# A change to a kernel

A Trainium2 kernel in Tile for eight cores. Each change is traced through the code before it is run; then its result is given, and at the end why.

## The inputs

From the reference program:

~~~python
kernel_name = 'mk_macaron_d1_jaxref_r4_f051a0'
~~~

The reference program's inputs, by name, type and shape, before any split over the cores:

~~~text
L0_attn_x: bfloat16 [1, 2048, 512]
L0_attn_wq: bfloat16 [512, 512]
L0_attn_wk: bfloat16 [512, 128]
L0_attn_wv: bfloat16 [512, 128]
L0_attn_wo: bfloat16 [512, 512]
L0_ffn_router_w: bfloat16 [8, 512]
L0_ffn_w1: bfloat16 [8, 512, 256]
L0_ffn_w2: bfloat16 [8, 512, 256]
L0_ffn_w3: bfloat16 [8, 256, 512]
~~~

## The kernel

This version passes the check below.

~~~python
import math
import ml_dtypes
import numpy as np
from concourse import bass, mybir
F = mybir.dt.float32
B = mybir.dt.bfloat16
AF = mybir.ActivationFunctionType
AL = mybir.AluOpType
ENG = mybir.EngineType
T, D, QH, KVH, HD, G = 2048, 512, 16, 4, 32, 4
NE, DFF = 8, 256
NC_ = 8
TOK = T // NC_
P = 128
GROUPS = [list(range(8))]
EPS = 1e-5
def input_shard_spec():
    return {}
def _tables():
    freqs = 1.0 / 10000.0 ** (np.arange(0, HD, 2, dtype=np.float32) / HD)
    t = np.arange(T, dtype=np.float32)
    ang = t[:, None] * freqs[None, :]
    cos = np.tile(np.cos(ang), (1, 2))
    sin = np.tile(np.sin(ang), (1, 2))
    cs = np.zeros((NC_, P, 2 * TOK + 16), np.float32)
    for c in range(NC_):
        tok = 8 * np.arange(TOK) + c
        cs[c, :, :TOK] = np.tile(cos[tok].T, (4, 1))
        cs[c, :, TOK:2 * TOK] = np.tile(sin[tok].T, (4, 1))
        p = np.arange(P)
        tk = 8 * (p % 16) + p // 16
        tq = 8 * np.arange(16) + c
        cs[c, :, 2 * TOK:] = (tk[:, None] <= tq[None, :])
    rot = np.zeros((P, 2 * P), np.float32)
    rot[:, :P] = np.eye(P)
    for g in range(4):
        for d in range(16):
            rot[g * 32 + d + 16, P + g * 32 + d] = -1.0
            rot[g * 32 + d, P + g * 32 + d + 16] = 1.0
    bf = ml_dtypes.bfloat16
    return cs.astype(bf), rot.astype(bf)
def kernel(tc, ins, outs):
    nc = tc.nc
    out = outs[0]
    x = ins["L0_attn_x"]
    cs_np, rot_np = _tables()
    cs_d = nc.inline_tensor(cs_np, name="rope_mask_tables")
    rot_d = nc.inline_tensor(rot_np, name="rot_ident")
    pid = nc.sync.partition_id()
    from contextlib import ExitStack
    with ExitStack() as es:
        cst = es.enter_context(tc.sbuf_pool(name="cst", bufs=1))
        wk_ = es.enter_context(tc.sbuf_pool(name="wrk", bufs=2))
        ps = es.enter_context(tc.psum_pool(name="ps", bufs=1))
        xr = x[0].rearrange("(j r) d -> r j d", r=NC_)
        xin = [cst.tile([P, D], B, name=f"xin{t}") for t in range(2)]
        w1 = [cst.tile([P, 4, DFF], B, name=f"w1_{e}") for e in range(NE)]
        w2 = [cst.tile([P, 4, DFF], B, name=f"w2_{e}") for e in range(NE)]
        w3 = [cst.tile([P, 2, D], B, name=f"w3_{e}") for e in range(NE)]
        src = [(w1, "L0_ffn_w1"), (w2, "L0_ffn_w2"), (w3, "L0_ffn_w3")]
        def load_w(eng, i, e):
            tl, nm = src[i]
            eng.dma_start(out=tl[e][:], in_=ins[nm][e].rearrange("(k p) f -> p k f", p=P))
        ri = cst.tile([P, 2 * P], B, name="ri")
        rw = cst.tile([NE, D], B, name="rw")
        load_w(nc.scalar, 0, 0)
        nc.scalar.dma_start(out=ri[:], in_=rot_d[:, :])
        nc.scalar.dma_start(out=rw[:], in_=ins["L0_ffn_router_w"][:, :])
        for t in range(2):
            nc.sync.dma_start(out=xin[t][:], in_=xr[bass.ds(pid, 1), t * P:(t + 1) * P, :].rearrange("o p d -> (o p) d"))
        load_w(nc.sync, 1, 0)
        load_w(nc.sync, 2, 0)
        for e in range(1, NE):
            for i in range(3):
                load_w(nc.sync, i, e)
        wk = cst.tile([P, 4, P], B, name="wk")
        nc.sync.dma_start(out=wk[:], in_=ins["L0_attn_wk"].rearrange("(p k) f -> p k f", p=P))
        wv = cst.tile([P, 4, P], B, name="wv")
        nc.sync.dma_start(out=wv[:], in_=ins["L0_attn_wv"].rearrange("(p k) f -> p k f", p=P))
        cs = cst.tile([P, 2 * TOK + 16], B, name="cs")
        nc.sync.dma_start(out=cs[:], in_=cs_d[bass.ds(pid, 1), :, :].rearrange("o p d -> (o p) d"))
        wq = cst.tile([P, 4, D], B, name="wq")
        nc.sync.dma_start(out=wq[:], in_=ins["L0_attn_wq"].rearrange("(p k) f -> p k f", p=P))
        wo = cst.tile([P, 4, D], B, name="wo")
        nc.sync.dma_start(out=wo[:], in_=ins["L0_attn_wo"].rearrange("(k p) f -> p k f", p=P))
        es.enter_context(tc.manual_schedule(engines={ENG.PE, ENG.Activation, ENG.DVE, ENG.Pool}))
        ident = ri[:, 0:P]
        rotm = ri[:, P:2 * P]
        mtile = lambda name, shape=(P, 512), dt=F: ps.tile(list(shape), dt, name=name, tag="m", bufs=2)
        nhalf = cst.tile([P, 1], F, name="nhalf")
        nc.gpsimd.memset(nhalf[:], -0.5)
        t8 = []
        for t in range(2):
            q_ = cst.tile([P, 8], F, name=f"t8_{t}")
            nc.vector.memset(q_[:], 3.0e38)
            t8.append(q_)
        KT = [cst.tile([P, 8, NC_, 16], B, name=f"KT{t}") for t in range(2)]
        VA = [cst.tile([P, 8, KVH * (HD + 1)], B, name=f"VA{t}") for t in range(2)]
        ev = [cst.tile([P, NC_, D], B, name=f"ev{t}") for t in range(2)]
        cc = es.enter_context(tc.collective(
            replica_groups=GROUPS, shared_outs=[a[:] for a in KT + VA + ev], sems=4))
        scopy, vcopy = nc.scalar.copy, nc.vector.tensor_copy
        def ln_stats(src):
            st = wk_.tile([P, 6], F, name="st", tag="st")
            mv = wk_.tile([P, 2], F, name="mv", tag="mv")
            ve = wk_.tile([P, 1], F, name="ve", tag="ve")
            rs = wk_.tile([P, 1], F, name="rs", tag="rs")
            nc.vector.bn_stats(st[:], src)
            nc.vector.bn_aggr(mv[:], st[:])
            nc.vector.tensor_scalar_add(ve[:], mv[:, 1:2], EPS)
            nc.gpsimd.tensor_tensor(rs[:], ve[:], nhalf[:], op=AL.pow)
            return src, mv, rs
        def ln_norm(st):
            src, mv, rs = st
            xn = wk_.tile([P, D], B, name="xn", tag="xn")
            nc.vector.tensor_scalar(xn[:], src, mv[:, 0:1], rs[:], op0=AL.subtract, op1=AL.mult)
            return xn
        def transpose_to(dst, xn, eng, strided=False):
            tp = mtile("tp", (P, 4, P), B)
            for k in range(4):
                nc.tensor.transpose(tp[:, k, :], xn[:, k::4] if strided else xn[:, k * P:(k + 1) * P], ident)
            eng(dst, tp[:])
        def router_logits(t, xnT):
            lg = mtile("lg", (P, NE))
            for k in range(4):
                nc.tensor.matmul(lg[:], xnT[:, k, :], rwT[:, k, :], start=(k == 0), stop=(k == 3))
            l = wk_.tile([P, NE], F, name="l", tag="l")
            nc.vector.tensor_copy(l[:], lg[:])
            return l
        def router_weights(t, l):
            m8 = wk_.tile([P, 8], F, name="m8", tag="m8")
            nc.vector.max(m8[:], l[:])
            mid = wk_.tile([P, 1], F, name="mid", tag="mid")
            nc.vector.tensor_scalar(mid[:], m8[:, 0:1], m8[:, 1:2], -0.5, op0=AL.add, op1=AL.mult)
            th = wk_.tile([P, NE], F, name="th", tag="th")
            nc.scalar.activation(th[:], l[:], AF.Tanh, bias=mid[:], scale=1.0)
            nc.vector.tensor_copy(t8[t][:, 0:2], m8[:, 0:2])
            r = wk_.tile([P, NE], F, name="r", tag="r")
            nc.vector.match_replace(r[:], t8[t][:], l[:], -3.0e38)
            sel = wk_.tile([P, NE], F, name="sel", tag="sel")
            nc.vector.tensor_tensor(sel[:], r[:], l[:], op=AL.not_equal)
            c0 = wk_.tile([P, NE], F, name="c0", tag="c0")
            nc.vector.scalar_tensor_tensor(c0[:], th[:], 1.0, sel[:], op0=AL.add, op1=AL.mult)
            c = wk_.tile([P, NE], B, name="c", tag="c")
            nc.vector.tensor_scalar(c[:], c0[:], 0.25, None, op0=AL.mult)
            return c
        def router_bcast(c, cb, eng):
            for h in range(2):
                cp = mtile("cp", (P, 4, P))
                for e in range(4):
                    nc.tensor.matmul(cp[:, e, :], c[:, 4 * h + e:4 * h + e + 1].to_broadcast([P, P]), ident, start=True, stop=True)
                eng(cb[:, 4 * h:4 * h + 4, :], cp[:])
        done = {}
        class Expert:
            def __init__(self, e, xnT, cb, n, tag):
                self.e, self.xnT, self.cb, self.n = e, xnT, cb, n
                self.gv = ps.tile([P, 2, 2, n], F, name="gv", tag=tag, bufs=2)
            def mms(self, i, w):
                for f in range(2):
                    for k in range(4):
                        nc.tensor.matmul(self.gv[:, i, f, :], w[:, k, f * P:(f + 1) * P], self.xnT[:, k, :], start=(k == 0), stop=(k == 3))
            def project(self):
                n = self.n
                self.mms(0, w1[self.e])
                self.mms(1, w2[self.e])
                th = wk_.tile([P, 2, n], F, name="fth", tag=f"fth{n}")
                nc.scalar.activation(th[:], self.gv[:, 0], AF.Tanh, scale=0.5)
                self.u = wk_.tile([P, 2, n], B, name="fu", tag=f"fu{n}")
                nc.vector.scalar_tensor_tensor(self.u[:], th[:], 1.0, self.gv[:, 0], op0=AL.add, op1=AL.mult)
                return self
            def combine(self):
                n = self.n
                uc = wk_.tile([P, 2, n], B, name="fuc", tag=f"fuc{n}")
                nc.vector.tensor_mul(uc[:], self.u[:], self.cb.unsqueeze(1).to_broadcast([P, 2, n]))
                self.h = wk_.tile([P, 2, n], B, name="fh", tag=f"fh{n}", bufs=10 if n == P else 5)
                nc.vector.scalar_tensor_tensor(self.h[:], uc[:], 0.5, self.gv[:, 1], op0=AL.mult, op1=AL.mult)
                return self
            def all(self):
                return self.project().combine()
            def down(self, acc, o=0):
                e, i = self.e, done.setdefault(id(acc), [0, acc])
                for f in range(2):
                    nc.tensor.matmul(acc[:], self.h[:, f, o:o + P], w3[e][:, f, :], start=(i[0] == 0 and f == 0), stop=(i[0] == NE - 1 and f == 1))
                i[0] += 1
        def ptile(name, tag, bufs=2):
            return ps.tile([P, D], F, name=name, tag=tag, bufs=bufs)
        xnTj = cst.tile([P, 4, 2, P], B, name="xnTj")
        cbj = cst.tile([P, NE, 2, P], B, name="cbj")
        st = [ln_stats(xin[t][:]) for t in range(2)]
        xn = [ln_norm(s_) for s_ in st]
        rwT = cst.tile([P, 4, NE], B, name="rwT")
        rps = mtile("rps", (P, 4, NE), B)
        for k in range(4):
            nc.tensor.transpose(rps[:, k, :], rw[:, k * P:(k + 1) * P], ri[0:NE, 0:NE])
        nc.scalar.copy(rwT[:], rps[:])
        for t in range(2):
            transpose_to(xnTj[:, :, t, :], xn[t], scopy)
        pd = []
        for kb in range(8):
            t_ = cst.tile([P, 4, 4, P], B, name=f"pd{kb}")
            if kb:
                nc.gpsimd.memset(t_[:, :, :, 0:16 * kb], 0.0)
            pd.append(t_)
        vb = [cst.tile([P, KVH, HD + 1], B, name=f"vb{t}") for t in range(2)]
        for t in range(2):
            nc.gpsimd.memset(vb[t][:], 1.0)
        acc1 = [ptile(f"acc1{t}", "o") for t in range(2)]
        x1 = [cst.tile([P, D], F, name=f"x1_{t}") for t in range(2)]
        xnT2 = [cst.tile([P, 4, P], B, name=f"xnT2_{t}") for t in range(2)]
        NJ = 4
        xj = xnTj[:].rearrange("p k t n -> p k (t n)")
        ls = [router_logits(t, xnTj[:, :, t, :]) for t in range(2)]
        cw = [router_weights(t, ls[t]) for t in range(2)]
        joint = [Expert(e, xj, cbj[:, e].rearrange("p t n -> p (t n)"), 2 * P, "s").project() for e in range(2)]
        for t in range(2):
            router_bcast(cw[t], cbj[:, :, t, :], scopy)
        for ex in joint:
            ex.combine()
        for e in range(2, NJ):
            joint.append(Expert(e, xj, cbj[:, e].rearrange("p t n -> p (t n)"), 2 * P, "s").all())
            joint[e - 2].down(acc1[0])
        def solo(e, t):
            return Expert(e, xnTj[:, :, t, :], cbj[:, e, t, :], P, "s")
        def ln2_stats(t):
            nc.vector.tensor_add(x1[t][:], acc1[t][:], xin[t][:])
            return ln_norm(ln_stats(x1[t][:]))
        pend = [joint[-2], joint[-1]]
        for i, e in enumerate(range(NJ, NE)):
            pend.append(solo(e, 0).all())
            pend.pop(0).down(acc1[0])
            if i < 2:
                joint[i].down(acc1[1], P)
        b = [solo(NJ, 1).all()]
        pend.pop(0).down(acc1[0])
        pend.pop(0).down(acc1[0])
        wkr = cst.tile([P, 4, KVH, 2, HD // 2], B, name="wkr")
        wkv = wk[:].rearrange("p k (g i d) -> p k g i d", g=4, i=2)
        for k in range(4):
            nc.gpsimd.tensor_scalar_mul(wkr[:, k, :, 0, :], wkv[:, k, :, 1, :], -1.0)
            nc.gpsimd.tensor_copy(wkr[:, k, :, 1, :], wkv[:, k, :, 0, :])
        xnA = ln2_stats(0)
        wqp = cst.tile([P, 4, 4, KVH, HD], B, name="wqp")
        for k in range(4):
            nc.vector.tensor_copy(wqp[:, k, :, :, :], wq[:, k, :].rearrange("p (g h d) -> p h g d", g=4, h=4))
        kT = [cst.tile([P, P], B, name=f"kT{t}") for t in range(2)]
        qT = [cst.tile([P, 4, P], B, name=f"qT{t}") for t in range(2)]
        def cos_sin(t):
            return cs[:, t * P:(t + 1) * P], cs[:, TOK + t * P:TOK + (t + 1) * P]
        def kv(t):
            X = xnT2[t]
            cosb, sinb = cos_sin(t)
            pk = ps.tile([P, 3, P], F, name="pk", tag="m", bufs=2)
            for i in range(3):
                for k in range(4):
                    if i == 2:
                        nc.tensor.matmul(pk[:, 2, :], X[:, k, :], wv[:, k, :], start=(k == 0), stop=(k == 3))
                    else:
                        w = wk[:, k, :] if i == 0 else wkr[:, k].rearrange("p g i d -> p (g i d)")
                        nc.tensor.matmul(pk[:, i, :], w, X[:, k, :], start=(k == 0), stop=(k == 3))
            ka = wk_.tile([P, P], F, name="ka", tag="ka")
            kb_ = wk_.tile([P, P], F, name="kb", tag="kb")
            nc.scalar.copy(vb[t][:, :, 0:HD], pk[:, 2, :].rearrange("p (g d) -> p g d", g=4))
            nc.vector.tensor_mul(ka[:], pk[:, 0, :], cosb)
            nc.vector.tensor_mul(kb_[:], pk[:, 1, :], sinb)
            nc.vector.tensor_add(kT[t][:], ka[:], kb_[:])
            n = cc.remote_dma_broadcast_einops(KT[t][:], kT[t][:], remote_sem=cc.sems[t], repeat="R p (k j) -> S p k R j", sizes={"k": 8})
            n += cc.remote_dma_broadcast_einops(VA[t][:], vb[t][:].rearrange("p g d -> p (g d)"), remote_sem=cc.sems[t], repeat="R (k j) f -> S (R j) k f", sizes={"k": 8})
            cc.wait_inc(cc.sems[t], n, acquire=[KT[t][:], VA[t][:]])
        def q_proj(t, eng):
            X = xnT2[t]
            pq = ps.tile([P, 4, P], F, name="pq", tag="m", bufs=2)
            for h in range(4):
                for k in range(4):
                    nc.tensor.matmul(pq[:, h, :], wqp[:, k, h].rearrange("p g d -> p (g d)"), X[:, k, :], start=(k == 0), stop=(k == 3))
            qb = wk_.tile([P, 4, P], B, name="qb", tag="qb")
            eng(qb[:], pq[:])
            return qb
        def q_rope(t, qb):
            cosb, sinb = cos_sin(t)
            pr = ps.tile([P, 4, P], F, name="pr", tag="m", bufs=2)
            nc.tensor.matmul(pr[:], rotm, qb[:], start=True, stop=True)
            a = wk_.tile([P, 4, P], B, name="ra", tag="ra")
            b_ = wk_.tile([P, 4, P], B, name="rb", tag="rb")
            nc.vector.tensor_mul(a[:], qb[:], cosb.unsqueeze(1).to_broadcast([P, 4, P]))
            nc.vector.tensor_mul(b_[:], pr[:], sinb.unsqueeze(1).to_broadcast([P, 4, P]))
            nc.vector.tensor_add(qT[t][:], a[:], b_[:])
        b.append(solo(NJ + 1, 1).all())
        joint[2].down(acc1[1], P)
        b.append(solo(NJ + 2, 1).all())
        b[0].down(acc1[1])
        transpose_to(xnT2[0][:], xnA, scopy, strided=True)
        joint[3].down(acc1[1], P)
        b[1].down(acc1[1])
        kv(0)
        b.append(solo(NJ + 3, 1).all())
        qb = q_proj(0, scopy)
        b[2].down(acc1[1])
        q_rope(0, qb)
        b[3].down(acc1[1])
        xnB = ln2_stats(1)
        scale = 1.0 / math.sqrt(HD)
        mask = cs[:, 2 * TOK:2 * TOK + 16]
        osb = [cst.tile([P, D], B, name=f"osb{t}") for t in range(2)]
        x2 = [cst.tile([P, D], F, name=f"x2_{t}") for t in range(2)]
        xnT3 = [cst.tile([P, 4, P], B, name=f"xnT3_{t}") for t in range(2)]
        cb2 = [cst.tile([P, NE, P], B, name=f"cb2_{t}") for t in range(2)]
        def attention(t, extra):
            o = [ps.tile([P, 8, HD + 1], F, name=f"o{i}", tag="o", bufs=2) for i in range(2)]
            nkb = 8 * (t + 1)
            def scores(kb):
                lo = max(0, 16 * (kb - 8 * t))
                diag = kb >= 8 * t
                kt = KT[kb // 8]
                pt = pd[kb - 8 * t] if diag else wk_.tile([P, 4, 4, P], B, name="pt", tag="pt", bufs=4)
                for gp in range(2):
                    s = ps.tile([P, 2, 4, P], F, name="sc", tag="s", bufs=2)
                    for gi in range(2):
                        g = 2 * gp + gi
                        nc.tensor.matmul(
                            s[:, gi, :, lo:P],
                            kt[32 * g:32 * g + 32, kb % 8, :, :].rearrange("p r j -> p (r j)"),
                            qT[t][32 * g:32 * g + 32, :, lo:P],
                            start=True, stop=True, tile_position=(32 * g, 0))
                    nc.scalar.activation(pt[:, 2 * gp:2 * gp + 2, :, lo:P], s[:, :, :, lo:P], AF.Exp, scale=scale)
                if diag:
                    dg = pt[:, :, :, lo:lo + 16].rearrange("p g h j -> p (g h) j")
                    nc.gpsimd.tensor_mul(dg, dg, mask.unsqueeze(1).to_broadcast([P, 16, 16]))
                return pt
            def pv(kb, pt):
                for g in range(4):
                    for h in range(4):
                        hh = 4 * g + h
                        nc.tensor.matmul(o[hh // 8][:, hh % 8, :], pt[:, g, h, :], VA[kb // 8][:, kb % 8, g * (HD + 1):(g + 1) * (HD + 1)],
                                         start=(kb == 0 and hh % 8 == 0), stop=(kb == nkb - 1), skip_group_check=True)
            pts = []
            for kb in range(nkb):
                pts.append(scores(kb))
                extra(kb)
                if kb >= 2:
                    pv(kb - 2, pts[kb - 2])
            pv(nkb - 2, pts[nkb - 2])
            pv(nkb - 1, pts[nkb - 1])
            for i in range(2):
                rd = wk_.tile([P, 8, 1], F, name="rd", tag="rd")
                nc.vector.reciprocal(rd[:], o[i][:, :, HD:HD + 1])
                nc.vector.tensor_mul(osb[t][:, 256 * i:256 * i + 256].rearrange("p (h d) -> p h d", h=8), o[i][:, :, 0:HD], rd[:].to_broadcast([P, 8, HD]))
        def out_proj(t, eng):
            oT = wk_.tile([P, 4, P], B, name="oT", tag="oT")
            transpose_to(oT[:], osb[t], eng)
            return oT
        def out_proj2(t, oT):
            po = mtile("po")
            for k in range(4):
                nc.tensor.matmul(po[:], oT[:, k, :], wo[:, k, :], start=(k == 0), stop=(k == 3))
            nc.vector.tensor_add(x2[t][:], po[:], x1[t][:])
            return ln_norm(ln_stats(x2[t][:]))
        box = {}
        def extra_a(kb):
            if kb == 2:
                transpose_to(xnT2[1][:], xnB, vcopy, strided=True)
            elif kb == 3:
                kv(1)
            elif kb == 4:
                box["qb"] = q_proj(1, vcopy)
            elif kb == 5:
                q_rope(1, box["qb"])
        attention(0, extra_a)
        ha = []
        def extra_b(kb):
            if kb == 1:
                box["oT"] = out_proj(0, vcopy)
            elif kb == 2:
                box["xn"] = out_proj2(0, box["oT"])
            elif kb == 4:
                transpose_to(xnT3[0][:], box["xn"], vcopy)
            elif kb == 5:
                box["c"] = router_weights(0, router_logits(0, xnT3[0][:]))
                ha.append(Expert(0, xnT3[0][:], cb2[0][:, 0, :], P, "m").project())
            elif kb == 6:
                router_bcast(box["c"], cb2[0][:], vcopy)
                ha[0].combine()
            if 6 <= kb < 13:
                ha.append(Expert(kb - 5, xnT3[0][:], cb2[0][:, kb - 5, :], P, "m").all())
        attention(1, extra_b)
        yb = [cst.tile([P, D], B, name=f"yb{t}") for t in range(2)]
        ov = out[0].rearrange("(t p r) d -> t p r d", t=2, r=NC_)
        def finish(t, acc):
            nc.vector.tensor_add(yb[t][:], acc[:], x2[t][:])
            n = cc.remote_dma_broadcast_einops(ev[t][:], yb[t][:], remote_sem=cc.sems[2 + t], repeat="R p f -> S p R f")
            cc.wait_inc(cc.sems[2 + t], n, acquire=[ev[t][:]])
            nc.sync.dma_start(out=ov[t], in_=ev[t][:])
        accA = ptile("acc2a", "s")
        for e in range(3):
            ha[e].down(accA)
        oT = out_proj(1, scopy)
        for e in range(3, 4):
            ha[e].down(accA)
        xnB = out_proj2(1, oT)
        for e in range(4, NE):
            ha[e].down(accA)
        transpose_to(xnT3[1][:], xnB, scopy)
        finish(0, accA)
        cB = router_weights(1, router_logits(1, xnT3[1][:]))
        hb = []
        for e in range(2):
            hb.append(Expert(e, xnT3[1][:], cb2[1][:, e, :], P, "o").project())
        router_bcast(cB, cb2[1][:], scopy)
        for e in range(2):
            hb[e].combine()
        accB = ptile("acc2b", "m")
        for e in range(2, NE):
            hb.append(Expert(e, xnT3[1][:], cb2[1][:, e, :], P, "o").all())
            hb[e - 2].down(accB)
        hb[-2].down(accB)
        hb[-1].down(accB)
        finish(1, accB)
~~~

## The check

Each version is built for the chip and then run in the instruction-level simulator with its race detector on. The run must end, and the outputs must be finite and agree with the reference within bounds. A version can fail by a data race, a semaphore race, a deadlock, NaN or inf, wrong values, a read of memory that it has not written, or a refusal by the build. The simulator fills memory that was never written with NaN and refuses most reads of bytes that still belong to an earlier tile. Tile gives a tile its slot at its first write; tiles of one tag take their slots in the order in which the code first writes them, while other ready work may be reordered; a deadlock over slots is found when the kernel is built. The race detector takes semaphore waits and drains, with what follows from them, as order. Queue order serves between TensorE's matmuls and transposes, except in the row-tile case below; on another engine it does not order a compute instruction's write after an earlier compute instruction's read, whatever the distance. It also counts as data races, when nothing orders them, two engines on one PSUM bank and 32-partition quadrant, reads included; two matmuls from different row tiles of one tiling mode into one bank and quadrant; and two Pool instructions in which different Q7 cores both read or both write the same 16 partitions, the cores being counted from each operand's start partition. A wait on an engine's compute instruction covers its earlier compute instructions. Most reads of SBUF or PSUM bytes last written under another tensor's name are refused, padding included.

## Change 1, to the kernel above

~~~diff
--- before.py
+++ after.py
@@ -52,6 +52,8 @@
         cst = es.enter_context(tc.sbuf_pool(name="cst", bufs=1))
         wk_ = es.enter_context(tc.sbuf_pool(name="wrk", bufs=2))
         ps = es.enter_context(tc.psum_pool(name="ps", bufs=1))
+        es1 = ExitStack()
+        ps1 = es1.enter_context(tc.psum_pool(name="ps1", bufs=1))
         xr = x[0].rearrange("(j r) d -> r j d", r=NC_)
         xin = [cst.tile([P, D], B, name=f"xin{t}") for t in range(2)]
         w1 = [cst.tile([P, 4, DFF], B, name=f"w1_{e}") for e in range(NE)]
@@ -94,6 +96,11 @@
             q_ = cst.tile([P, 8], F, name=f"t8_{t}")
             nc.vector.memset(q_[:], 3.0e38)
             t8.append(q_)
+        warm = cst.tile([P, D], B, name="warm")
+        nc.vector.memset(warm[:], 0.0)
+        wps = mtile("wps")
+        for i in range(11):
+            nc.tensor.matmul(wps[:], warm[:, 0:P], warm[:], start=True, stop=True)
         KT = [cst.tile([P, 8, NC_, 16], B, name=f"KT{t}") for t in range(2)]
         VA = [cst.tile([P, 8, KVH * (HD + 1)], B, name=f"VA{t}") for t in range(2)]
         ev = [cst.tile([P, NC_, D], B, name=f"ev{t}") for t in range(2)]
@@ -152,17 +159,21 @@
                 eng(cb[:, 4 * h:4 * h + 4, :], cp[:])
         done = {}
         class Expert:
-            def __init__(self, e, xnT, cb, n, tag):
-                self.e, self.xnT, self.cb, self.n = e, xnT, cb, n
-                self.gv = ps.tile([P, 2, 2, n], F, name="gv", tag=tag, bufs=2)
+            def __init__(self, e, xnT, cb, pool, tag, bufs):
+                n = self.n = P
+                self.e, self.xnT, self.cb = e, xnT, cb
+                self.gv = pool.tile([P, 2, 2, n], F, name="gv", tag=tag, bufs=bufs)
             def mms(self, i, w):
                 for f in range(2):
                     for k in range(4):
                         nc.tensor.matmul(self.gv[:, i, f, :], w[:, k, f * P:(f + 1) * P], self.xnT[:, k, :], start=(k == 0), stop=(k == 3))
+            def mm(self, i):
+                self.mms(i, (w1, w2)[i][self.e])
+                return self
             def project(self):
+                return self.mm(0).mm(1).silu()
+            def silu(self):
                 n = self.n
-                self.mms(0, w1[self.e])
-                self.mms(1, w2[self.e])
                 th = wk_.tile([P, 2, n], F, name="fth", tag=f"fth{n}")
                 nc.scalar.activation(th[:], self.gv[:, 0], AF.Tanh, scale=0.5)
                 self.u = wk_.tile([P, 2, n], B, name="fu", tag=f"fu{n}")
@@ -172,7 +183,7 @@
                 n = self.n
                 uc = wk_.tile([P, 2, n], B, name="fuc", tag=f"fuc{n}")
                 nc.vector.tensor_mul(uc[:], self.u[:], self.cb.unsqueeze(1).to_broadcast([P, 2, n]))
-                self.h = wk_.tile([P, 2, n], B, name="fh", tag=f"fh{n}", bufs=10 if n == P else 5)
+                self.h = wk_.tile([P, 2, n], B, name="fh", tag=f"fh{n}", bufs=12)
                 nc.vector.scalar_tensor_tensor(self.h[:], uc[:], 0.5, self.gv[:, 1], op0=AL.mult, op1=AL.mult)
                 return self
             def all(self):
@@ -207,32 +218,30 @@
         acc1 = [ptile(f"acc1{t}", "o") for t in range(2)]
         x1 = [cst.tile([P, D], F, name=f"x1_{t}") for t in range(2)]
         xnT2 = [cst.tile([P, 4, P], B, name=f"xnT2_{t}") for t in range(2)]
-        NJ = 4
-        xj = xnTj[:].rearrange("p k t n -> p k (t n)")
-        ls = [router_logits(t, xnTj[:, :, t, :]) for t in range(2)]
-        cw = [router_weights(t, ls[t]) for t in range(2)]
-        joint = [Expert(e, xj, cbj[:, e].rearrange("p t n -> p (t n)"), 2 * P, "s").project() for e in range(2)]
-        for t in range(2):
-            router_bcast(cw[t], cbj[:, :, t, :], scopy)
-        for ex in joint:
+        def ffn1(e, t):
+            return Expert(e, xnTj[:, :, t, :], cbj[:, e, t, :], ps1, "gv", 4)
+        cw = [router_weights(t, router_logits(t, xnTj[:, :, t, :])) for t in range(2)]
+        first = [ffn1(0, 0).project(), ffn1(0, 1).project()]
+        router_bcast(cw[0], cbj[:, :, 0, :], scopy)
+        first.append(ffn1(1, 0).mm(0))
+        router_bcast(cw[1], cbj[:, :, 1, :], scopy)
+        first[2].mm(1).silu()
+        for ex in first:
             ex.combine()
-        for e in range(2, NJ):
-            joint.append(Expert(e, xj, cbj[:, e].rearrange("p t n -> p (t n)"), 2 * P, "s").all())
-            joint[e - 2].down(acc1[0])
-        def solo(e, t):
-            return Expert(e, xnTj[:, :, t, :], cbj[:, e, t, :], P, "s")
+        queue = [(first[0], 0), (first[1], 1), (first[2], 0)]
+        for e, t in [(2, 0), (1, 1), (3, 0), (4, 0), (5, 0), (2, 1), (6, 0), (7, 0), (3, 1), (4, 1)]:
+            queue.append((ffn1(e, t).all(), t))
+            ex, u = queue.pop(0)
+            ex.down(acc1[u])
+            if len(queue) > 2 and (e, t) != (4, 1):
+                ex, u = queue.pop(0)
+                ex.down(acc1[u])
+        while queue[0][1] == 0:
+            ex, u = queue.pop(0)
+            ex.down(acc1[u])
         def ln2_stats(t):
             nc.vector.tensor_add(x1[t][:], acc1[t][:], xin[t][:])
             return ln_norm(ln_stats(x1[t][:]))
-        pend = [joint[-2], joint[-1]]
-        for i, e in enumerate(range(NJ, NE)):
-            pend.append(solo(e, 0).all())
-            pend.pop(0).down(acc1[0])
-            if i < 2:
-                joint[i].down(acc1[1], P)
-        b = [solo(NJ, 1).all()]
-        pend.pop(0).down(acc1[0])
-        pend.pop(0).down(acc1[0])
         wkr = cst.tile([P, 4, KVH, 2, HD // 2], B, name="wkr")
         wkv = wk[:].rearrange("p k (g i d) -> p k g i d", g=4, i=2)
         for k in range(4):
@@ -284,62 +293,70 @@
             nc.vector.tensor_mul(a[:], qb[:], cosb.unsqueeze(1).to_broadcast([P, 4, P]))
             nc.vector.tensor_mul(b_[:], pr[:], sinb.unsqueeze(1).to_broadcast([P, 4, P]))
             nc.vector.tensor_add(qT[t][:], a[:], b_[:])
-        b.append(solo(NJ + 1, 1).all())
-        joint[2].down(acc1[1], P)
-        b.append(solo(NJ + 2, 1).all())
-        b[0].down(acc1[1])
+        def ffn1_b(e):
+            queue.append((ffn1(e, 1).all(), 1))
+            queue.pop(0)[0].down(acc1[1])
+        ffn1_b(5)
         transpose_to(xnT2[0][:], xnA, scopy, strided=True)
-        joint[3].down(acc1[1], P)
-        b[1].down(acc1[1])
+        ffn1_b(6)
         kv(0)
-        b.append(solo(NJ + 3, 1).all())
         qb = q_proj(0, scopy)
-        b[2].down(acc1[1])
+        ffn1_b(7)
         q_rope(0, qb)
-        b[3].down(acc1[1])
+        for ex, u in queue:
+            ex.down(acc1[1])
         xnB = ln2_stats(1)
+        es1.close()
+        es2 = ExitStack()
+        ps2 = es2.enter_context(tc.psum_pool(name="ps2", bufs=1))
         scale = 1.0 / math.sqrt(HD)
         mask = cs[:, 2 * TOK:2 * TOK + 16]
         osb = [cst.tile([P, D], B, name=f"osb{t}") for t in range(2)]
         x2 = [cst.tile([P, D], F, name=f"x2_{t}") for t in range(2)]
         xnT3 = [cst.tile([P, 4, P], B, name=f"xnT3_{t}") for t in range(2)]
         cb2 = [cst.tile([P, NE, P], B, name=f"cb2_{t}") for t in range(2)]
-        def attention(t, extra):
+        def attention(t, order, extra):
             o = [ps.tile([P, 8, HD + 1], F, name=f"o{i}", tag="o", bufs=2) for i in range(2)]
-            nkb = 8 * (t + 1)
-            def scores(kb):
+            def scores(kb, pt, gp):
                 lo = max(0, 16 * (kb - 8 * t))
+                kt = KT[kb // 8]
+                s = ps2.tile([P, 2, 4, P], F, name="sc", tag="s", bufs=2)
+                for gi in range(2):
+                    g = 2 * gp + gi
+                    nc.tensor.matmul(
+                        s[:, gi, :, lo:P],
+                        kt[32 * g:32 * g + 32, kb % 8, :, :].rearrange("p r j -> p (r j)"),
+                        qT[t][32 * g:32 * g + 32, :, lo:P],
+                        start=True, stop=True, tile_position=(32 * g, 0))
+                nc.scalar.activation(pt[:, 2 * gp:2 * gp + 2, :, lo:P], s[:, :, :, lo:P], AF.Exp, scale=scale)
+                if kb >= 8 * t:
+                    dg = pt[:, 2 * gp:2 * gp + 2, :, lo:lo + 16].rearrange("p g h j -> p (g h) j")
+                    nc.vector.tensor_mul(dg, dg, mask.unsqueeze(1).to_broadcast([P, 8, 16]))
+            def pv(kb, pt, gp):
+                for h in range(8):
+                    g = 2 * gp + h // 4
+                    nc.tensor.matmul(o[gp][:, h, :], pt[:, g, h % 4, :], VA[kb // 8][:, kb % 8, g * (HD + 1):(g + 1) * (HD + 1)],
+                                     start=(kb == order[0] and h == 0), stop=(kb == order[-1]), skip_group_check=True)
+            prev = None
+            for i, kb in enumerate(order):
                 diag = kb >= 8 * t
-                kt = KT[kb // 8]
-                pt = pd[kb - 8 * t] if diag else wk_.tile([P, 4, 4, P], B, name="pt", tag="pt", bufs=4)
-                for gp in range(2):
-                    s = ps.tile([P, 2, 4, P], F, name="sc", tag="s", bufs=2)
-                    for gi in range(2):
-                        g = 2 * gp + gi
-                        nc.tensor.matmul(
-                            s[:, gi, :, lo:P],
-                            kt[32 * g:32 * g + 32, kb % 8, :, :].rearrange("p r j -> p (r j)"),
-                            qT[t][32 * g:32 * g + 32, :, lo:P],
-                            start=True, stop=True, tile_position=(32 * g, 0))
-                    nc.scalar.activation(pt[:, 2 * gp:2 * gp + 2, :, lo:P], s[:, :, :, lo:P], AF.Exp, scale=scale)
+                pt = pd[kb - 8 * t] if diag else wk_.tile([P, 4, 4, P], B, name="pt", tag="pt", bufs=3)
+                scores(kb, pt, 0)
                 if diag:
-                    dg = pt[:, :, :, lo:lo + 16].rearrange("p g h j -> p (g h) j")
-                    nc.gpsimd.tensor_mul(dg, dg, mask.unsqueeze(1).to_broadcast([P, 16, 16]))
-                return pt
-            def pv(kb, pt):
-                for g in range(4):
-                    for h in range(4):
-                        hh = 4 * g + h
-                        nc.tensor.matmul(o[hh // 8][:, hh % 8, :], pt[:, g, h, :], VA[kb // 8][:, kb % 8, g * (HD + 1):(g + 1) * (HD + 1)],
-                                         start=(kb == 0 and hh % 8 == 0), stop=(kb == nkb - 1), skip_group_check=True)
-            pts = []
-            for kb in range(nkb):
-                pts.append(scores(kb))
-                extra(kb)
-                if kb >= 2:
-                    pv(kb - 2, pts[kb - 2])
-            pv(nkb - 2, pts[nkb - 2])
-            pv(nkb - 1, pts[nkb - 1])
+                    scores(kb, pt, 1)
+                if prev:
+                    pv(*prev, 0)
+                if not diag:
+                    extra(i, 0)
+                    scores(kb, pt, 1)
+                if prev:
+                    pv(*prev, 1)
+                if diag:
+                    extra(i, 0)
+                extra(i, 1)
+                prev = (kb, pt)
+            for gp in range(2):
+                pv(*prev, gp)
             for i in range(2):
                 rd = wk_.tile([P, 8, 1], F, name="rd", tag="rd")
                 nc.vector.reciprocal(rd[:], o[i][:, :, HD:HD + 1])
@@ -355,33 +372,43 @@
             nc.vector.tensor_add(x2[t][:], po[:], x1[t][:])
             return ln_norm(ln_stats(x2[t][:]))
         box = {}
-        def extra_a(kb):
-            if kb == 2:
+        def extra_a(i, part):
+            if part == 0:
+                return
+            if i == 1:
                 transpose_to(xnT2[1][:], xnB, vcopy, strided=True)
-            elif kb == 3:
+            elif i == 2:
                 kv(1)
-            elif kb == 4:
+            elif i == 3:
                 box["qb"] = q_proj(1, vcopy)
-            elif kb == 5:
+            elif i == 4:
                 q_rope(1, box["qb"])
-        attention(0, extra_a)
+        attention(0, list(range(8)), extra_a)
         ha = []
-        def extra_b(kb):
-            if kb == 1:
+        def ffn2_a(e):
+            return Expert(e, xnT3[0][:], cb2[0][:, e, :], ps, "m", 2)
+        def extra_b(i, part):
+            if i >= 9:
+                if part == 0:
+                    ha.append(ffn2_a(i - 9).mm(0))
+                else:
+                    ha[-1].mm(1).silu().combine()
+                return
+            if part == 0:
+                return
+            if i == 1:
                 box["oT"] = out_proj(0, vcopy)
-            elif kb == 2:
+            elif i == 2:
                 box["xn"] = out_proj2(0, box["oT"])
-            elif kb == 4:
+            elif i == 5:
                 transpose_to(xnT3[0][:], box["xn"], vcopy)
-            elif kb == 5:
+            elif i == 6:
                 box["c"] = router_weights(0, router_logits(0, xnT3[0][:]))
-                ha.append(Expert(0, xnT3[0][:], cb2[0][:, 0, :], P, "m").project())
-            elif kb == 6:
+            elif i == 8:
                 router_bcast(box["c"], cb2[0][:], vcopy)
-                ha[0].combine()
-            if 6 <= kb < 13:
-                ha.append(Expert(kb - 5, xnT3[0][:], cb2[0][:, kb - 5, :], P, "m").all())
-        attention(1, extra_b)
+        attention(1, [0] + list(range(8, 16)) + list(range(1, 8)), extra_b)
+        es2.close()
+        ps3 = es.enter_context(tc.psum_pool(name="ps3", bufs=1))
         yb = [cst.tile([P, D], B, name=f"yb{t}") for t in range(2)]
         ov = out[0].rearrange("(t p r) d -> t p r d", t=2, r=NC_)
         def finish(t, acc):
@@ -389,28 +416,28 @@
             n = cc.remote_dma_broadcast_einops(ev[t][:], yb[t][:], remote_sem=cc.sems[2 + t], repeat="R p f -> S p R f")
             cc.wait_inc(cc.sems[2 + t], n, acquire=[ev[t][:]])
             nc.sync.dma_start(out=ov[t], in_=ev[t][:])
-        accA = ptile("acc2a", "s")
-        for e in range(3):
-            ha[e].down(accA)
+        accA = ps3.tile([P, D], F, name="accA", tag="acc", bufs=2)
+        ha.append(ffn2_a(7).all())
+        ha[0].down(accA)
         oT = out_proj(1, scopy)
-        for e in range(3, 4):
+        for e in range(1, 3):
             ha[e].down(accA)
         xnB = out_proj2(1, oT)
-        for e in range(4, NE):
+        for e in range(3, NE):
             ha[e].down(accA)
         transpose_to(xnT3[1][:], xnB, scopy)
         finish(0, accA)
+        def ffn2_b(e):
+            return Expert(e, xnT3[1][:], cb2[1][:, e, :], ps3 if e % 2 else ps, "gv" if e % 2 else "o", 2)
         cB = router_weights(1, router_logits(1, xnT3[1][:]))
-        hb = []
-        for e in range(2):
-            hb.append(Expert(e, xnT3[1][:], cb2[1][:, e, :], P, "o").project())
+        hb = [ffn2_b(e).project() for e in range(3)]
         router_bcast(cB, cb2[1][:], scopy)
-        for e in range(2):
-            hb[e].combine()
-        accB = ptile("acc2b", "m")
-        for e in range(2, NE):
-            hb.append(Expert(e, xnT3[1][:], cb2[1][:, e, :], P, "o").all())
-            hb[e - 2].down(accB)
-        hb[-2].down(accB)
-        hb[-1].down(accB)
+        for ex in hb:
+            ex.combine()
+        accB = ps3.tile([P, D], F, name="accB", tag="acc", bufs=2)
+        for e in range(3, NE):
+            hb.append(ffn2_b(e).all())
+            hb[e - 3].down(accB)
+        for ex in hb[-3:]:
+            ex.down(accB)
         finish(1, accB)
~~~

### Trace

1. The diff, in order.
   - `ps1` is a new PSUM pool, closed by `es1.close()`.
   - `warm` (1 KiB per partition) and `wps` (tag "m") are added with 11 matmuls.
   - `Expert` now has n = 128, a pool and bufs argument, and `mm`/`silu` as separate pieces. Tag "fh128" gets 12 slots.
   - The first FFN is reordered: `first` holds three experts and `queue` replaces `joint`/`pend`/`b`.
   - Attention takes `order`, scores come from `ps2` tag "s", the mask multiply moves from Pool to DVE, and "pt" goes from 4 slots to 3.
   - `extra_b` is re-timed by index.
   - `ps3` holds "acc" (2) and "gv" (2). `hb` projects three experts before its broadcast.

2. Does PSUM fit? `ps` has "m" 2 + "o" 2 = 4 banks (an "o" tile is 8·33·4 = 1056 B, padded to one bank). A gv tile is 2·2·128·4 = 2048 B, one bank, so `ps1` takes 4 and the sum is 8. `ps2` has two "sc" tiles of 2·4·128·4 = 4096 B, so 4 banks. `ps3` has 2 + 2. Each of the three pools is open alone beside `ps`, so all 8 banks are filled and never exceeded.

3. SBUF: the n = 256 tags (fh256 5·1024 B, and fth, fu, fuc at 256) vanish. "pt" loses 4 KiB, "fh128" gains 1 KiB and `warm` adds 1 KiB. The total shrinks.

4. Warm-up: `nc.vector.memset(warm[:], 0.0)` writes every byte before the matmuls read it. The output is [128,512] fp32, exactly one bank, each with start=True. `wps` is never read, and its slot is free after the last matmul. The values are zeros, and later "m" tiles follow on the same TensorE queue.

5. First FFN, slots of "gv" (4): `first` holds (0,0), (0,1), (1,0) before any combine, so three banks are live. No shortage there.

6. The same trip for the other tags of `Expert`. `th` is tag "fth128" with the pool's two slots; its only reader is the `self.u` instruction directly after, so each is freed at once. `self.u = wk_.tile([P, 2, n], B, name="fu", tag=f"fu{n}")` gives no bufs, and `wk_` is opened with `bufs=2`, so "fu128" has two slots. Who frees a `u`? Only `nc.vector.tensor_mul(uc[:], self.u[:], ...)` in `combine`.
   - `ffn1(0, 0).project()`: u0 takes slot 0.
   - `ffn1(0, 1).project()`: u1 takes slot 1.
   - `first[2].mm(1).silu()`: u2 is first written by a DVE `scalar_tensor_tensor` and needs a free slot.
   - `for ex in first: ex.combine()` comes after that, and its `tensor_mul` is the first read of u0.
   
   So u2 needs a release by an instruction that the code places later on the same engine, DVE.

7. Could the DVE run u0's combine ahead of u2's write? Its inputs would be ready: `cbj[:, 0, 0, :]` is filled by scalar copies that do not need u2. But the kernel enters `tc.manual_schedule(engines={ENG.PE, ENG.Activation, ENG.DVE, ENG.Pool})` before this code, and that list names DVE. Read as its name says, DVE keeps the written order, so the write of u2 stands in front of `first[0].combine()`. The Trainium skill page on the PSUM buffer states that the VectorE queue is strict FIFO, so the chip would not pass over it either. u2 waits for a slot, the release waits for the combine, and the combine stands behind u2: a cycle. The body of `manual_schedule` is not printed. If it left DVE free to reorder, the combine could be hoisted.

8. Did the previous code ever have three live? `joint` projected two (`for e in range(2)`) and combined both before the next. `hb` projected two. In `extra_b`, only `ha[0]` was pending. The old maximum was exactly two, so it fitted the two slots. The new code exceeds that, and "fh128" was raised to 12 while "fu" was left alone.

9. `hb = [ffn2_b(e).project() for e in range(3)]` followed by `for ex in hb: ex.combine()` repeats the pattern: the third u needs a slot that only the combines after it free. It is the same fault, a second time.

10. Down order. The queue starts with (0,0), (1→t), written as e/t: 0/0, 0/1, 1/0. First trip appends 2/0 and pops 0/0, then 0/1 since four minus one exceeds two, leaving 1/0, 2/0. Middle trip 5/0 pops 3/0. Last trip 4/1 pops 7/0, leaving 3/1, 4/1. acc1[0] has received experts 0 to 7, eight downs, so `i[0] == NE - 1` holds on the last. `ffn1_b` 5, 6, 7 pop 3/1, 4/1, 5/1, and the final loop does 6/1, 7/1: also eight. Live "fh" tiles stay far below 12.

11. Attention: for t = 1, `order` is 0, 8..15, 1..7. `start` at kb 0, h = 0 clears the bits of the bank of `o[gp]`; later h find clear bits and overwrite, then accumulate. The two row tiles of one `gp` write `s[:, 0]` and `s[:, 1]`, 2048 B each, in different banks. Columns below `lo` of `pd` are zeroed by the memsets. `nc.vector.tensor_mul(dg, dg, mask...)` has SBUF operands starting at partition 0. "pt" with three slots needs the current and previous tile only.

12. `extra_b`: i = 9..15 gives experts 0..6 and `ffn2_a(7)` completes eight. The broadcast at i = 8 precedes the first combine at i = 9. Each "m" gv is freed by its combine at part 1. `accB` takes the second "acc" slot. `hb` uses "o" for 0 and 2 and "gv" for 1, which suffices in PSUM.

13. Ranking: the sums, banks, accumulation groups and first writes hold. The fault met first is the third live `fu` tile over two slots at `first[2].mm(1).silu()`, a slot cycle on DVE under the manual order, which the build would find. The `hb` case would follow. The forecast is a deadlock; the doubt is only whether DVE order is truly fixed.

Verdict before the run: it deadlocks (chance of passing: 17 in 100).

### Result

The version deadlocked.

~~~text
concourse.bass_interp.DeadlockException: Deadlock detected!
Tile fu_400 (needed by I-401, InstTensorScalarPtr from kernel.py::180) is waiting for a slot of tag 'fu128' of pool 'wrk' (bufs=2); all of that tag's slots are held by fu_334, fu_355.
If the tiles on a line above must be live at the same time, raise bufs= for their tag or give some of them another tag.
Core 0, ins I-403, InstTensorTensor from kernel.py::185 deadlocked waiting for instruction I-401, InstTensorScalarPtr from kernel.py::180 to start in instruction I-403
Core 0, ins I-405, InstTensorScalarPtr from kernel.py::187 deadlocked waiting for instruction I-403, InstTensorTensor from kernel.py::185 to complete in instruction I-405
Core 0, ins I-407, InstTensorTensor from kernel.py::185 deadlocked waiting for instruction I-403, InstTensorTensor from kernel.py::185 to start in instruction I-407
Core 0, ins I-407, InstTensorTensor from kernel.py::185 deadlocked waiting for instruction I-405, InstTensorScalarPtr from kernel.py::187 to start in instruction I-407
Core 0, ins I-409, InstTensorScalarPtr from kernel.py::187 deadlocked waiting for instruction I-407, InstTensorTensor from kernel.py::185 to complete in instruction I-409
Core 0, ins I-409, InstTensorScalarPtr from kernel.py::187 deadlocked waiting for instruction I-405, InstTensorScalarPtr from kernel.py::187 to start in instruction I-409
Core 0, ins I-411, InstTensorTensor from kernel.py::185 deadlocked waiting for instruction I-401, InstTensorScalarPtr from kernel.py::180 to complete in instruction I-411
Core 0, ins I-411, InstTensorTensor from kernel.py::185 deadlocked waiting for instruction I-409, InstTensorScalarPtr from kernel.py::187 to start in instruction I-411
Core 0, ins I-411, InstTensorTensor from kernel.py::185 deadlocked waiting for instruction I-407, InstTensorTensor from kernel.py::185 to start in instruction I-411
Core 0, ins I-413, InstTensorScalarPtr from kernels/til
~~~

## Trying a fix

Step 6 found it, and step 9 its repeat in `hb`. `fu_400` is the third `u`, written by I-401 at line 180; `fu_334` and `fu_355` are the first two. I-403, the first combine's multiply, waits for I-401 to start. Three slots serve both places.

~~~diff
--- before.py
+++ after.py
@@ -177,5 +177,5 @@
                 th = wk_.tile([P, 2, n], F, name="fth", tag=f"fth{n}")
                 nc.scalar.activation(th[:], self.gv[:, 0], AF.Tanh, scale=0.5)
-                self.u = wk_.tile([P, 2, n], B, name="fu", tag=f"fu{n}")
+                self.u = wk_.tile([P, 2, n], B, name="fu", tag=f"fu{n}", bufs=3)
                 nc.vector.scalar_tensor_tensor(self.u[:], th[:], 1.0, self.gv[:, 0], op0=AL.add, op1=AL.mult)
                 return self
~~~

Three slots hold every `u` projected before a combine, in `first` and in `hb`, so the write no longer waits for a later DVE instruction. The extra slot costs 2·128·2 = 512 B per partition, less than the removed n = 256 tags gave back. The remaining risk is a fault hidden behind the deadlock, in the reuse of PSUM banks by `ps2` and `ps3` or in the reordered attention; the counts there appear sound. Chance of passing: 86 in 100.

The patched version passed the check.

The run confirms that three slots of "fu128" let the build finish and that the rest of change 1 passes, both groups of three projections included; the patched version was not run on a chip. The patch cures the fault for the check. It adds no wait, keeps every part of the change and costs one slot of 512 B per partition. `first` and `hb` share the line, so no other place needs mending.

## Why change 1 failed

The rule is that of slots against live tiles: where an engine's order is fixed and the write that needs a slot stands in it before the instruction that frees the first tile, a tag needs as many slots as tiles are live before that instruction. It comes from the code, where `manual_schedule` lists `ENG.DVE`, and from the message's start wait. Before the change, `joint` and `hb` each projected with `for e in range(2)` and then combined, so two slots were enough.

On a chip. The build stops while the instructions are being ordered, so no program exists and nothing reaches a chip.

The trace in hindsight. Steps 6 and 7 decided it and hold: step 6 counted three live `u` tiles over two slots, and step 7 closed the cycle through the DVE order.

Step 7 left one doubt, because the body of `manual_schedule` is not printed. The message settles it: the combine's multiply waits for the third write "to start".

Step 9 named a second instance, three `ffn2_b(e).project()` before the combines. The build stopped at the first, so the failing version never showed it as a fault of its own. The patched version keeps those three projections and passes with three slots.

To carry over. When a change starts more pieces of work before the step that frees their tiles, count the live tiles of every tag in the chain, those with the pool's default bufs included. If the instruction that frees a tile is ordered after the write that needs its slot, by the same engine's fixed order or through waits between engines, that tag needs as many slots as its tiles live at once.
